# A change to a kernel

A Trainium2 kernel in raw Bass. Each change is traced through the code before it is run; then its result is given, and at the end why.

## The inputs

From the reference program:

~~~python
kernel_name = 'mk_perceiver_d2_seqx_r4_3bd6bf'
~~~

The reference program's inputs, by name, type and shape:

~~~text
x: float32 [1, 128, 256]
ctx_1024: float32 [1, 12544, 256]
mask_BxS2_bk0: bool [1, 12544]
L0_xattn_Wq: float32 [256, 1024]
L0_xattn_Wkv: float32 [256, 2048]
L0_xattn_Wo: float32 [1024, 256]
L0_xattn_bo: float32 [256]
L0_attn_alpha: float32 []
L0_attn_Wq: float32 [256, 256]
L0_attn_bq: float32 [256]
L0_attn_Wk: float32 [256, 256]
L0_attn_bk: float32 [256]
L0_attn_Wv: float32 [256, 256]
L0_attn_bv: float32 [256]
L0_attn_W_o: float32 [16, 16, 16]
L0_attn_Wfc: float32 [256, 256]
L0_attn_bfc: float32 [256]
L0_ffn_Wg: float32 [256, 8]
L0_ffn_bg: float32 [8]
L0_ffn_W1: float32 [8, 256, 512]
L0_ffn_b1: float32 [8, 512]
L0_ffn_W2: float32 [8, 512, 256]
L0_ffn_b2: float32 [8, 256]
L1_xattn_W: float32 [256, 256]
L1_xattn_b: float32 [256]
L1_attn_W_xproj: float32 [256, 96]
L1_attn_W_dt: float32 [64, 256]
L1_attn_b_dt: float32 [256]
L1_attn_A_log: float32 [256, 16]
L1_attn_D: float32 [256]
L1_ffn_gate_w: float32 [32, 256]
L1_ffn_gate_bias: float32 [32]
L1_ffn_expert_gate: float32 [32, 128, 256]
L1_ffn_expert_up: float32 [32, 128, 256]
L1_ffn_expert_down: float32 [32, 256, 128]
L1_ffn_shared_gate: float32 [256, 256]
L1_ffn_shared_up: float32 [256, 256]
L1_ffn_shared_down: float32 [256, 256]
~~~

## The kernel

This version passes the check below. Parts that the changes do not touch are left out, as marked.

~~~python
from contextlib import ExitStack
import concourse.bass as bass
from concourse import mybir
F32 = mybir.dt.float32
F32R = mybir.dt.float32r
BF16 = mybir.dt.bfloat16
I32 = mybir.dt.int32
U8 = mybir.dt.uint8
ALU = mybir.AluOpType
ACT = mybir.ActivationFunctionType
AX_X = mybir.AxisListType.X
P = 128
D = 256
KT = D // P
EPS = 1e-5
BIG = 1e30
NT = 7
CK = NT * P
HK = CK // 2
H0, DH0 = 16, 64
# ... lines 21 to 28 left out
def build(nc, t, out):
    with ExitStack() as top:
        def sb(name, shape, dt=F32, ctx=top):
            return ctx.enter_context(nc.sbuf_tensor(name, shape, dt))
        ps = top.enter_context(nc.psum_tensor("ps", [P, 8, 512], F32))
        named = {}
        def sem(name):
            if name not in named:
                named[name] = top.enter_context(nc.semaphore(name))
            return named[name]
# ... lines 39 to 44 left out
        def keep(name, shape, dt=F32):
            v[name] = sb(name, shape, dt)
            return v[name]
# ... lines 48 to 52 left out
        vare = keep("vare", [P, 1])
        minus_half = keep("minus_half", [P, 1])
        rstd = keep("rstd", [P, 1])
# ... lines 56 to 65 stand in the diff
        keep("zero", [P, 1])
        def norm_vector(dve, n):
            if n > 0:
# ... lines 69 to 73 left out
            nc.vector.tensor_scalar(xn[:, :], res[:, :], mv[:, 0:1], rstd[:, 0:1], ALU.subtract,
# ... lines 75 to 137 left out
    return ps[:, 0:2, :].rearrange("p b (m q) -> p (b m) q", q=P)
def stage_context(nc, t, sb, sem, link, ps, norms, v):
    norm_vector, norm_pool, norm_tensor = norms
# ... lines 141 to 149 stand in the diff
    PAIRS = H0 // 2
    V_AT = (0, 1, 2, 3, 4, 5, 7)
    v_steps = [u for u in range(steps - HG) if u % HG in V_AT]
    LG = 2 * KT
    later_at = [steps - 8, steps - 7, steps - 6, steps - 5, steps - 2, steps - 1]
    with ExitStack() as keep:
        U = sb("U", [P, H0, P], F32, keep)
        den = sb("den", [P, H0], F32, keep)
        rden = sb("rden", [P, H0], F32, keep)
        qh = sb("qh", [P, PAIRS, P], F32R, keep)
        ql = sb("ql", [P, PAIRS, P], F32R, keep)
        Kh = sb("Kh", [P, RING, CK], F32R, keep)
# ... lines 162 to 170 stand in the diff
        nmx = sb("nmx", [P, 1], F32, keep)
        al = sb("al", [P, 8], F32, keep)
        rs = sb("rs", [P, 8], F32, keep)
# ... lines 174 to 177 left out
        with ExitStack() as at_end:
            wo = sb("wo", [P, PAIRS, D], F32, at_end)
            oT = sb("oT", [P, PAIRS, P], F32, at_end)
        V0 = sb("V0", [P, NT, HG, P], F32R, keep)
        with ExitStack() as at_start:
            wq = sb("wq", [P, KT, W], F32, at_start)
            wk = sb("wk", [P, KT, W], F32, at_start)
# ... lines 185 to 197 stand in the diff
            return (p // 2) % RING, slice((p % 2) * HK, (p % 2 + 1) * HK)
        wx_first = Vraw[:, 0, :].rearrange("p (k n) -> p k n", k=KT)
        def v_high(g, i):
            return V[g % 2][:, i, :, 0:DH0]
        def v_low(g, i):
            return V[g % 2][:, i, :, DH0:P]
        def by_row(x):
            return x.rearrange("p t (s q) -> p s t q", s=2)
        def by_head(x):
            return x.rearrange("p (h c) -> p h c", c=DH0)
        with nc.Block() as block:
            @block.sync
            def _(sp):
                sp.dma_start(res[:, :], t["x"]).then_inc(sem("x_in"), 16)
                sp.dma_start(raw[:, :, :], t["ctxT"][0]).then_inc(sem("rawT_in"), 16)
# ... lines 213 to 220 left out
                sp.dma_start(v["bx"][:, :], t["bx"]).then_inc(sem("wx_early"), 16)
                sp.dma_start(v["brow"][:, :], t["brow"]).then_inc(sem("post_in"), 16)
                for c in range(1, chunks + 2):
# ... lines 224 to 237 stand in the diff
                    b = c % 2
                    pool.wait_ge(sem("rawT_in"), 16 * (c + 1))
                    if c >= 2:
                        pool.wait_ge(sem("piece_done"), H0 * (c - 1))
                    nc.gpsimd.tensor_copy(cTh[b][:, :, :], raw[:, :, :]).then_inc(sem("cT_split"), 1)
                    pool.wait_ge(sem("cT_split"), 2 * c + 1)
                    nc.gpsimd.tensor_tensor(cTl[b][:, :, :], raw[:, :, :], cTh[b][:, :, :].bitcast(F32),
                                            ALU.subtract).then_inc(sem("cT_split"), 1)
                def split_quarters(c):
                    b, quarter = c % 2, HK
                    pool.wait_ge(sem("rawT_in"), 16 * (c + 1))
                    pool.wait_ge(sem("piece_done"), H0 * (c - 1))
# ... lines 250 to 253 left out
                    ins.then_inc(sem("cT_split"), 1)
                    pool.wait_ge(sem("cT_split"), 2 * c + 1)
# ... lines 256 to 260 left out
                    ins.then_inc(sem("cT_split"), 1)
                def split_weight(w, high, low, arrived, split):
                    pool.wait_ge(sem(arrived), 32)
                    link(pool, nc.gpsimd.tensor_copy(high[:, :, right], w[:, :, right]), "pool_chain")
                    nc.gpsimd.tensor_tensor(low[:, :, right], w[:, :, right], high[:, :, right].bitcast(F32),
                                            ALU.subtract).then_inc(sem(split), 1)
                def split_values(j):
                    g, i = j // NT + 1, j % NT
                    pool.wait_ge(sem("vraw_ready"), j + 1)
                    if g == 1:
# ... lines 271 to 273 left out
                        pool.wait_ge(sem("wk_right"), 1)
                        pool.wait_ge(sem("wv_right"), 1)
                    else:
                        pool.wait_ge(sem("pv_done"), HG * (g - 1))
                    link(pool, nc.gpsimd.tensor_copy(v_high(g, i), by_head(Vraw[:, j % 2, :])), "pool_chain")
                    nc.gpsimd.tensor_tensor(v_low(g, i), by_head(Vraw[:, j % 2, :]), v_high(g, i).bitcast(F32),
                                            ALU.subtract).then_inc(sem("v_split"), 1)
                link(pool, nc.gpsimd.memset(v["zero"][:, :], 0.0), "pool_chain")
                link(pool, nc.gpsimd.memset(v["ident"][:, :], 0.0), "pool_chain")
                nc.gpsimd.affine_select(out=v["ident"][:, :], in_=v["ident"][:, :], compare_op=ALU.not_equal,
                                        fill=1.0, base=0, pattern=[[1, P]],
                                        channel_multiplier=-1).then_inc(sem("ident_ready"), 1)
# ... lines 286 to 288 left out
                split_weight(wk, wkh, wkl, "wk_in", "wk_right")
                pool.wait_ge(sem("wx_early"), 32)
                link(pool, nc.gpsimd.tensor_copy(v["d_wxh"][:, :, :], wx_first), "pool_chain")
                nc.gpsimd.tensor_tensor(v["d_wxl"][:, :, :], wx_first, v["d_wxh"][:, :, :].bitcast(F32),
                                        ALU.subtract).then_inc(sem("wx_split"), 1)
                split_context(1)
                link(pool, nc.gpsimd.memset(v["ones"][:, :], 1.0), "pool_chain")
                link(pool, nc.gpsimd.memset(v["hmask"][:, :], 1.0), "pool_chain")
                link(pool, nc.gpsimd.affine_select(out=v["hmask"][:, :], in_=v["hmask"][:, :], compare_op=ALU.is_ge,
                                                   fill=0.0, base=0, pattern=[[-DH1, HPT]],
# ... lines 299 to 313 stand in the diff
                nc.scalar.copy(cTh[0][:, :, :], raw[:, :, :]).then_inc(sem("cT_split"), 1)
                act.wait_ge(sem("wk_in"), 16)
                nc.scalar.copy(wkh[:, :, left], wk[:, :, left]).then_inc(sem("wk_left"), 1)
                act.wait_ge(sem("wv_in"), 16)
                nc.scalar.copy(wvh[:, :, left], wv[:, :, left]).then_inc(sem("wv_left"), 1)
                def high_parts(p):
                    act.wait_ge(sem("piece_done"), p + 1)
                    if p // 2 >= RING:
                        act.wait_ge(sem("scores_done"), p // 2 - RING + 1)
                    slot, cols = piece_of(p)
                    nc.scalar.copy(Kh[:, slot, cols], ps[:, piece_bank(p), 0:HK]).then_inc(sem("kh_ready"), 1)
                def exp_step(u):
                    par, h, b = (u // H0) % 2, u % H0, u % 8
                    act.wait_ge(sem("max_done"), u + 1)
                    if u >= 8:
# ... lines 329 to 335 stand in the diff
                    act.wait_ge(sem("wx_early"), 32)
                    m, cols = (G % LG) // 2, slice((G % 2) * HK, (G % 2 + 1) * HK)
                    nc.scalar.activation(v["d_kT"][G // LG][:, m, cols], ps[:, bank, 0:HK], ACT.Relu,
                                         bias=v["bx"][:, m:m + 1], scale=1.0).then_inc(sem("dkT_ready"), 1)
                for p in range(AHEAD):
                    high_parts(p)
                    if p == 1:
                        act.wait_ge(sem("q_done"), 1)
                        nc.scalar.activation(qh[:, :, :], q_ps(ps), ACT.Copy, scale=SCALE).then_inc(sem("qh_ready"), 1)
                for i in range(NT):
                    act.wait_ge(sem("v_done"), i + 1)
# ... lines 347 to 378 stand in the diff
                nc.vector.memset(den[:, :], 0.0)
                link(dve, nc.vector.memset(nm[:, :, :].rearrange("p a h -> p (a h)"), BIG), "post_chain")
                dve.wait_ge(sem("x_in"), 16)
                norm_vector(dve, 0)
                def low_parts(p):
                    dve.wait_ge(sem("kh_ready"), p + 1)
                    slot, cols = piece_of(p)
                    nc.vector.tensor_tensor(Kl[:, slot, cols], ps[:, piece_bank(p), 0:HK], Kh[:, slot, cols].bitcast(F32),
                                            ALU.subtract).then_inc(sem("kl_ready"), 1)
                def max_step(u):
                    par, h = (u // H0) % 2, u % H0
                    dve.wait_ge(sem("max_done"), u)
                    dve.wait_ge(sem("scores_done"), u // 2 + 1)
                    nc.vector.tensor_reduce(nmx[:, :], S[u % 2], mybir.AxisListType.XY, ALU.max,
                                            negate=True).then_inc(sem("chunk_max"), 1)
                    dve.wait_ge(sem("chunk_max"), u + 1)
                    nc.vector.tensor_scalar(nm[:, par, h:h + 1], nmx[:, :], nm[:, 1 - par, h:h + 1], None,
# ... lines 396 to 408 stand in the diff
                    dve.wait_ge(sem("u_added"), steps - H0 + h + 2)
                    nc.vector.reciprocal(rden[:, h:h + 2], den[:, h:h + 2])
                    link(dve, nc.vector.tensor_tensor(U[:, h:h + 2, 0:DH0], U[:, h:h + 2, 0:DH0], U[:, h:h + 2, DH0:P],
                                                      ALU.add), "post_chain")
                    nc.vector.tensor_tensor(U[:, h, :].rearrange("p (s c) -> p s c", s=2), U[:, h:h + 2, 0:DH0],
                                            rden[:, h:h + 2].unsqueeze(2).broadcast_to([P, 2, DH0]),
                                            ALU.mult).then_inc(sem("U_scaled"), 1)
                dve.wait_ge(sem("cT_split"), 1)
                nc.vector.tensor_tensor(cTl[0][:, :, :], raw[:, :, :], cTh[0][:, :, :].bitcast(F32),
                                        ALU.subtract).then_inc(sem("cT_split"), 1)
                dve.wait_ge(sem("wk_left"), 1)
                nc.vector.tensor_tensor(wkl[:, :, left], wk[:, :, left], wkh[:, :, left].bitcast(F32),
                                        ALU.subtract).then_inc(sem("wk_left"), 1)
                dve.wait_ge(sem("wv_left"), 1)
                nc.vector.tensor_tensor(wvl[:, :, left], wv[:, :, left], wvh[:, :, left].bitcast(F32),
                                        ALU.subtract).then_inc(sem("wv_left"), 1)
                for p in range(AHEAD):
                    low_parts(p)
                    if p == 1:
                        dve.wait_ge(sem("qh_ready"), 1)
                        nc.vector.scalar_tensor_tensor(ql[:, :, :], q_ps(ps), SCALE, qh[:, :, :].bitcast(F32), ALU.mult,
                                                       ALU.subtract).then_inc(sem("ql_ready"), 1)
                for i in range(NT):
                    dve.wait_ge(sem("first_vh"), i + 1)
                    nc.vector.tensor_tensor(v_low(0, i), by_head(ps[:, first_bank(i), :]), v_high(0, i).bitcast(F32),
                                            ALU.subtract).then_inc(sem("first_vl"), 1)
# ... lines 435 to 467 stand in the diff
                nc.vector.tensor_tensor(res[:, :], res[:, :], ps[:, 0, 0:D], ALU.add).then_inc(sem("res_ready"), 1)
            @block.tensor
            def _(pe):
# ... lines 471 to 474 left out
                def project_q():
                    pe.wait_ge(sem("wq_in"), 16)
                    for m in range(PAIRS):
# ... lines 478 to 481 left out
                def piece(p):
                    c, m, half, n = p // H0, (p % H0) // 2, p % 2, 0
                    for w, x in ((wkh, cTh[c % 2]), (wkh, cTl[c % 2]), (wkl, cTh[c % 2])):
                        if p % H0 == 0 and n == KT:
                            pe.wait_ge(sem("cT_split"), 2 * c + 2)
                        if p == 0 and n == 2 * KT:
                            pe.wait_ge(sem("wk_left"), 2)
                        for k in range(KT):
                            mm = nc.tensor.matmul(ps[:, piece_bank(p), 0:HK], w[:, k, m * P:(m + 1) * P],
                                                  x[:, k, half * HK:(half + 1) * HK],
                                                  start=(n == 0), stop=(n == 3 * KT - 1))
                            n += 1
                    mm.then_inc(sem("piece_done"), 1)
                def values(g, i, bank):
                    c, n = g // 2, 0
                    cols = (left, right)[g % 2]
                    for x, w in ((cTh[c % 2], wvh), (cTl[c % 2], wvh), (cTh[c % 2], wvl)):
                        for k in range(KT):
                            mm = nc.tensor.matmul(ps[:, bank, :], x[:, k, i * P:(i + 1) * P], w[:, k, cols],
                                                  start=(n == 0), stop=(n == 3 * KT - 1))
                            n += 1
                    mm.then_inc(sem("v_done"), 1)
                def scores(pair):
                    m, slot = pair % PAIRS, pair % RING
                    for half in range(2):
                        keys, n = slice(half * HK, (half + 1) * HK), 0
                        for w, x in ((qh, Kh), (qh, Kl), (ql, Kh)):
                            for s in range(2):
                                mm = nc.tensor.matmul(S[s][:, half, :], w[halves[s], m, :], x[halves[s], slot, keys],
                                                      start=(n == 0), stop=(n == 2))
# ... lines 512 to 535 stand in the diff
                def later_keys(G, bank):
                    c = chunks + G // LG
                    if G == 0:
                        pe.wait_ge(sem("wx_split"), 1)
                    if G % LG == 0:
                        pe.wait_ge(sem("cT_split"), 2 * c + 2)
                    if 0 < G < len(later_at):
                        pe.wait_ge(sem("dkT_ready"), G)
                    relu_keys(nc, v, G % LG, cTh[c % 2], cTl[c % 2], ps[:, bank, 0:HK]).then_inc(sem("dk_done"), 1)
                def turn_heads(pairs, bank):
                    pe.wait_ge(sem("U_scaled"), pairs[-1] + 1)
                    for i, m in enumerate(pairs):
                        mm = nc.tensor.transpose(ps[:, bank, i * P:(i + 1) * P], U[:, 2 * m, :], ident[:, :])
                    mm.then_inc(sem("heads_turned"), 1)
                def project(pairs):
                    for m in pairs:
                        mm = nc.tensor.matmul(ps[:, 0, 0:D], oT[:, m, :], wo[:, m, :], start=False,
                                              stop=(m == PAIRS - 1))
                    return mm
                pe.wait_ge(sem("cT_split"), 1)
                pe.wait_ge(sem("wk_left"), 1)
                piece(0)
                piece(1)
                project_q()
                piece(2)
                piece(3)
# ... lines 562 to 567 stand in the diff
                        pe.wait_ge(sem("kl_ready"), i + 2)
                    else:
                        pe.wait_ge(sem("first_vl"), i - 1)
                    values(0, i, first_bank(i))
# ... lines 572 to 645 stand in the diff
    norm_vector, norm_pool, norm_tensor = norms
    res, xnT = v["res"], v["xnT"]
# ... lines 648 to 651 left out
    with ExitStack() as own:
# ... lines 653 to 673 left out
        with nc.Block() as block:
# ... lines 675 to 745 left out
            def _(act):
                act.wait_ge(sem("logits1_done"), 1)
                nc.scalar.activation(sc[:, :], ps[:, 6, 0:E1], ACT.Exp, scale=-1.0).then_inc(sem("logits1_exp"), 1)
# ... lines 749 to 788 left out
def stage_scan(nc, t, sb, sem, link, ps, norms, v):
    norm_vector, norm_pool, norm_tensor = norms
    res, xn, xnT, ones, tri = v["res"], v["xn"], v["xnT"], v["ones"], v["tri"]
# ... lines 792 to 795 left out
    with ExitStack() as own:
# ... lines 797 to 819 left out
        with nc.Block() as block:
# ... lines 821 to 841 left out
            def _(act):
                act.wait_ge(sem("absz_ready"), 1)
                nc.scalar.activation(u[:, :], u[:, :], ACT.Exp, scale=-1.0).then_inc(sem("u_ready"), 1)
                act.wait_ge(sem("alog_in"), 16)
                nc.scalar.activation(ea[:, :], ea[:, :], ACT.Exp).then_inc(sem("ea_done"), 1)
# ... lines 847 to 851 left out
                for n in range(NB):
                    b = n % 2
                    act.wait_ge(sem("neg_ready"), n + 1)
                    nc.scalar.activation(inv[b][:, :], inv[b][:, :], ACT.Exp).then_inc(sem("inv_ready"), 1)
                    if n >= 2:
                        act.wait_ge(sem("y4_ready"), n - 1)
                    nc.scalar.activation(R[b][:, :], bank2(2 * b), ACT.Exp).then_inc(sem("R_ready"), 1)
            @block.vector
            def _(dve):
# ... lines 861 to 907 left out
                def outputs(n):
# ... lines 909 to 912 left out
                    nc.vector.tensor_reduce(y[:, n * BD:(n + 1) * BD], cn(la[n][:, :]), AX_X, ALU.add).then_inc(sem("y4_ready"), 1)
# ... lines 914 to 930 left out
            def _(pe):
# ... lines 932 to 959 left out
                def sums(n):
# ... lines 961 to 974 left out
def stage_relu_context(nc, t, sb, sem, link, ps, norms, v):
    norm_vector, norm_pool, norm_tensor = norms
    res, xnT, ident, wx, bx = v["res"], v["xnT"], v["ident"], v["wx"], v["bx"]
    chunks = t["ctxT"].shape[0]
# ... lines 979 to 990 left out
    with ExitStack() as own:
        raw, cTh, cTl, kT = v["d_raw"], v["d_cTh"], v["d_cTl"], v["d_kT"]
# ... lines 993 to 1003 left out
        prob = sb("d_prob", [P, 2, HK], F32, own)
# ... lines 1005 to 1009 left out
        nm = sb("d_nm", [P, 2], F32, own)
        nmx = sb("d_nmx", [P, 1], F32, own)
        al = sb("d_al", [P, 2], F32, own)
        rs = sb("d_rs", [P, 2], F32, own)
        S = ps[:, 2:4, 0:HK]
# ... lines 1015 to 1025 left out
        with nc.Block() as block:
            @block.sync
            def _(sp):
# ... lines 1029 to 1034 left out
                for C in range(4 + SKIP, chunks):
# ... lines 1036 to 1040 left out
                    sp.dma_start(raw[C % 2][:, :, :], t["ctxT"][C]).then_inc(sem(f"dctx_in{C % 2}"), 16)
# ... lines 1042 to 1044 left out
            def _(pool):
                def split_low(C):
                    pool.wait_ge(sem("dcTh_ready"), C + 1 - SKIP)
                    nc.gpsimd.tensor_tensor(cTl[C % 2][:, :, :], raw[C % 2][:, :, :], cTh[C % 2][:, :, :].bitcast(F32),
                                            ALU.subtract).then_inc(sem("dcTl_ready"), 1)
# ... lines 1050 to 1063 left out
            def _(act):
# ... lines 1065 to 1071 left out
                                         scale=1.0).then_inc(sem("dkT_ready"), 1)
# ... lines 1073 to 1080 left out
                def exp_step(c):
                    b = c % 2
                    act.wait_ge(sem("dmax_done"), c + 1)
                    act.wait_ge(sem("du_free"), max(c, 1))
                    nc.scalar.activation(al[:, b:b + 1], nm[:, 1 - b:2 - b], ACT.Exp, bias=nm[:, b:b + 1], scale=-1.0)
                    nc.scalar.activation(prob[:, :, :], Sm[:, :, :], ACT.Exp, bias=nm[:, b:b + 1], scale=1.0,
                                         accum_out=rs[:, b:b + 1]).then_inc(sem("dexp_done"), 1)
# ... lines 1088 to 1118 left out
                        dve.wait_ge(sem("dkT_ready"), KG * c + g + 1)
# ... lines 1120 to 1176 left out
            def _(pe):
                def turn_keys(c, n):
                    pe.wait_ge(sem("dkT_ready"), KG * (c + 1))
# ... lines 1180 to 1184 left out
                def scores(c):
                    halves = [slice(half * HK, (half + 1) * HK) for half in range(2)]
                    if c >= 1:
                        pe.wait_ge(sem("dmasked"), c)
                    for half, cols in enumerate(halves):
                        pe.wait_ge(sem("dkTh_ready"), KG * c + half + 3)
                        for q in (qh, ql):
                            for k in range(KT):
                                nc.tensor.matmul(S[:, half, :], q[:, k, :], kTh[:, k, cols],
                                                 start=(q is qh and k == 0), stop=False)
                    for half, cols in enumerate(halves):
                        pe.wait_ge(sem("dkTl_ready"), KG * c + half + 3)
                        for k in range(KT):
                            mm = nc.tensor.matmul(S[:, half, :], qh[:, k, :], kTl[:, k, cols], start=False,
                                                  stop=(k == KT - 1))
                    mm.then_inc(sem("ds_done"), 1)
                def weighted_sum(c):
                    b, n = c % 2, 0
                    pe.wait_ge(sem("du_free"), c + 1)
                    pe.wait_ge(sem("dkNl_ready"), NG * (c + 1))
                    pe.wait_ge(sem("dpTl_ready"), 2 * c + 2)
                    for p, x in ((pTh, kNh[b]), (pTh, kNl[b]), (pTl, kNh[b])):
                        for k in range(NT):
                            mm = nc.tensor.matmul(O, p[:, k * P:(k + 1) * P], x[:, k, :], start=(n == 0), stop=(n == 3 * NT - 1))
                            n += 1
                    mm.then_inc(sem("dpv_done"), 1)
                def keys(G):
                    C = G // KG
                    pe.wait_ge(sem("dkT_ready"), G - 1)
# ... lines 1214 to 1270 left out
def stage_mix0(nc, t, sb, sem, link, ps, norms, v):
    norm_vector, norm_pool, norm_tensor = norms
    res, xnT, ident = v["res"], v["xnT"], v["ident"]
    w1, w2, b1 = v["w1"], v["w2"], v["b1"]
    FT = F0 // P
    with ExitStack() as own:
# ... lines 1277 to 1287 left out
        with nc.Block() as block:
# ... lines 1289 to 1294 left out
            def _(pool):
# ... lines 1296 to 1299 left out
                nc.gpsimd.affine_select(out=v["below"][:, :, :], in_=v["below"][:, :, :], compare_op=ALU.is_gt,
                                        fill=0.0, base=0, pattern=[[1, E1], [-1, E1]],
                                        channel_multiplier=0).then_inc(sem("consts_ready"), 1)
# ... lines 1303 to 1318 left out
                dve.wait_ge(sem("consts_ready"), 2)
# ... lines 1320 to 1349 left out
            def _(act):
                def rectified(e):
# ... lines 1352 to 1354 left out
                    for f in range(FT):
                        ins = nc.scalar.activation(hT[e % 2][:, f, :], ps[:, e % 4, f * P:(f + 1) * P], ACT.Relu,
                                                   bias=b1[:, e * FT + f:e * FT + f + 1], scale=1.0)
# ... lines 1358 to 1402 left out
def stage_band(nc, t, sb, sem, link, ps, norms, v):
    norm_vector, norm_pool, norm_tensor = norms
    res, xnT, ident, ones, hmask = (v[n] for n in ("res", "xnT", "ident", "ones", "hmask"))
    SCALE = DH1 ** -0.5
    MAX_W, MIN_W = 120.0, 24.0
    with ExitStack() as own:
# ... lines 1409 to 1423 left out
        oT = sb("b_oT", [P, KT, P], F32, own)
# ... lines 1425 to 1460 left out
                dve.wait_ge(sem("consts_ready"), 1)
                dve.wait_ge(sem("band_in"), 96)
# ... lines 1463 to 1466 left out
                nc.vector.tensor_tensor(dist[:, :], v["disti"][:, 0, :], v["disti"][:, 1, :], ALU.max)
# ... lines 1468 to 1500 left out
                    nc.vector.tensor_tensor(wox[:, m, :, :], v["awo"][:, m, :].unsqueeze(1).broadcast_to([P, HPT, DH1]),
                                            hmask[:, :].unsqueeze(2).broadcast_to([P, HPT, DH1]),
                                            ALU.mult).then_inc(sem("wox_ready"), 1)
# ... lines 1504 to 1524 left out
                act.wait_ge(sem("band_in"), 96)
# ... lines 1526 to 1538 left out
                pe.wait_ge(sem("band_in"), 96)
# ... lines 1540 to 1549 left out
                nc.tensor.matmul(ps[:, 1, 0:D], ones[0:1, :], v["brow"][0:1, D:2 * D], start=True, stop=False)
                for k in range(KT):
                    mm = nc.tensor.matmul(ps[:, 1, 0:D], xnT[:, k, :], v["av"][:, k, :], start=False, stop=(k == KT - 1))
# ... lines 1553 to 1588 left out
                pe.wait_ge(sem("band_in"), 112)
                nc.tensor.matmul(ps[:, 1, 0:D], ones[0:1, :], v["brow"][0:1, 2 * D:3 * D], start=True, stop=False)
# ... lines 1591 to 1593 left out
def layout(inputs):
    import numpy as np
    a = {k: np.asarray(x) for k, x in inputs.items()}
    def rows(w):
# ... lines 1598 to 1644 left out
~~~

## The check

Each version is built for the chip and then run in the instruction-level simulator with its race detector on. The run must end, and the outputs must be finite and agree with the reference within bounds. A version can fail by a data race, a semaphore race, a deadlock, NaN or inf, wrong values, a read of memory that it has not written, or a refusal by the build. The simulator fills memory that was never written with NaN and refuses most reads of bytes that still belong to an earlier tile. The race detector takes semaphore waits and drains, with what follows from them, as order. Queue order serves between TensorE's matmuls and transposes, except in the row-tile case below; on another engine it does not order a compute instruction's write after an earlier compute instruction's read, whatever the distance. It also counts as data races, when nothing orders them, two engines on one PSUM bank and 32-partition quadrant, reads included; two matmuls from different row tiles of one tiling mode into one bank and quadrant; and two Pool instructions in which different Q7 cores both read or both write the same 16 partitions, the cores being counted from each operand's start partition. A wait on an engine's compute instruction covers its earlier compute instructions. Most reads of SBUF or PSUM bytes last written under another tensor's name are refused, padding included.

## Change 1, to the kernel above

~~~diff
--- before.py
+++ after.py
@@ -56,10 +56,12 @@
         ident = keep("ident", [P, P])
         keep("ones", [P, P])
         keep("hmask", [P, HPT])
-        keep("disti", [P, 2, P], I32)
+        raw = keep("raw", [P, KT, CK])
+        spread = raw[:, :, :].rearrange("p k n -> p (k n)")
+        v["disti"] = spread[:, 3 * KT * D:3 * KT * D + 2 * P].bitcast(I32).rearrange("p (a q) -> p a q", a=2)
         keep("brow", [1, 3 * D])
-        for name in ("aq", "ak", "av"):
-            keep(name, [P, KT, D])
+        for i, name in enumerate(("aq", "ak", "av")):
+            v[name] = spread[:, i * KT * D:(i + 1) * KT * D].rearrange("p (k n) -> p k n", k=KT)
         keep("awo", [P, KT, DH1])
         keep("abqk", [P, 2 * KT])
         keep("alpha", [P, 1])
@@ -141,9 +143,10 @@
     res, xnT, ident, ones = v["res"], v["xnT"], v["ident"], v["ones"]
     chunks = t["ctxT"].shape[0]
     steps = H0 * chunks
-    AHEAD = 4
+    AHEAD = 5
     RING = 2
     HG = 8
+    cycles = steps // 2
     SCALE = DH0 ** -0.5
     W = H0 * DH0
     WG = HG * DH0
@@ -162,9 +165,9 @@
         Kl = sb("Kl", [P, RING, CK], F32R, keep)
         cTh = [sb(f"cTh{i}", [P, KT, CK], F32R, keep) for i in range(2)]
         cTl = [sb(f"cTl{i}", [P, KT, CK], F32R, keep) for i in range(2)]
-        raw = sb("raw", [P, KT, CK], F32, keep)
+        raw = v["raw"]
         Vraw = sb("Vraw", [P, 2, WG], F32, keep)
-        prob = sb("prob", [P, 2, HK], F32, keep)
+        prob = [sb(f"prob{i}", [P, 2, HK], F32, keep) for i in range(2)]
         pT = [sb(f"pT{i}", [P, NT, 2, P], F32R, keep) for i in range(2)]
         osb = [v["xn"][:, i * P:(i + 1) * P] for i in range(2)]
         nm = sb("nm", [P, 2, H0], F32, keep)
@@ -185,13 +188,25 @@
             wv = sb("wv", [P, KT, W], F32, at_start)
         V = [V0, sb("V1", [P, NT, HG, P], F32R, keep)]
         S = [ps[:, 2 * i:2 * i + 2, 0:HK] for i in range(2)]
-        pT_ps = ps[:, 4:6, 0:HK].rearrange("p s (t q) -> p s t q", q=P // 2)
-        O_ps = ps[:, 4:6, HK:512]
-        OT_ps = ps[:, 6, 0:2 * P]
         halves = (slice(0, DH0), slice(DH0, P))
         left, right = slice(0, WG), slice(WG, W)
+        def banks(c):
+            return (4, 5) if c % 2 == 0 else (6, 7)
+        def turned_banks(u):
+            return banks(u // 2 + u % 2)
+        def turned(u):
+            first = turned_banks(u)[0]
+            return ps[:, first:first + 2, 0:HK].rearrange("p s (t q) -> p s t q", q=P // 2)
+        def value_bank(u):
+            return banks(u // 2)[0]
+        def sum_of(u):
+            bank = 5 if u == steps - 1 else banks(u // 2 + 1 - u % 2)[0]
+            return ps[:, bank, 0:2 * P]
+        def back_of(u):
+            odd = 1 if u >= steps - 2 else u % 2
+            return ps[:, 0:4, HK:512].rearrange("p (s a) n -> p a s n", a=2)[:, odd, :, :]
         def piece_bank(p):
-            return 4 + p % 4 if p < AHEAD else 7
+            return 4 + p % 4 if p < AHEAD else banks((p - AHEAD) // 2)[1]
         def first_bank(i):
             return (5, 6, 7, 6, 7, 6, 7)[i]
         def piece_of(p):
@@ -224,14 +239,16 @@
                     sp.wait_ge(sem("cT_split"), 2 * c)
                     sp.dma_start(raw[:, :, :], t["ctxT"][c % chunks]).then_inc(sem("rawT_in"), 16)
                     if c == 1:
-                        for name in ("aq", "ak", "av", "awo"):
-                            sp.dma_start(v[name][:, :, :], t[name]).then_inc(sem("band_in"), 16)
+                        sp.dma_start(v["awo"][:, :, :], t["awo"]).then_inc(sem("band_in"), 16)
                         sp.dma_start(v["abqk"][:, :], t["abqk"]).then_inc(sem("band_in"), 16)
                         sp.dma_start(v["alpha"][:, :], t["alpha"].partition_broadcast(P)).then_inc(sem("band_in"), 16)
                     if c == chunks:
                         sp.wait_ge(sem("pv_done"), steps - HG)
                         sp.wait_ge(sem("post_in"), 16)
                         sp.dma_start(wo[:, :, :], t["wo0"]).then_inc(sem("post_in"), 16)
+                sp.wait_ge(sem("cT_split"), 2 * (chunks + 2))
+                for name in ("aq", "ak", "av"):
+                    sp.dma_start(v[name], t[name]).then_inc(sem("band_in"), 16)
             @block.gpsimd
             def _(pool):
                 def split_context(c):
@@ -299,15 +316,16 @@
                                                    channel_multiplier=1), "pool_chain")
                 nc.gpsimd.affine_select(out=v["hmask"][:, :], in_=v["hmask"][:, :], compare_op=ALU.is_ge,
                                         fill=0.0, base=DH1 - 1, pattern=[[DH1, HPT]], channel_multiplier=-1)
-                nc.gpsimd.iota(v["disti"][:, 0, :], pattern=[[2, P]], base=0, channel_multiplier=-2)
-                nc.gpsimd.iota(v["disti"][:, 1, :], pattern=[[-2, P]], base=0,
-                               channel_multiplier=2).then_inc(sem("consts_ready"), 1)
                 for u in range(steps - HG):
                     if u in v_steps:
                         split_values(v_steps.index(u))
                     elif u % H0 == H0 - 2:
                         split_context(u // H0 + 2)
                 split_quarters(chunks + 1)
+                pool.wait_ge(sem("cT_split"), 2 * (chunks + 2))
+                nc.gpsimd.iota(v["disti"][:, 0, :], pattern=[[2, P]], base=0, channel_multiplier=-2)
+                nc.gpsimd.iota(v["disti"][:, 1, :], pattern=[[-2, P]], base=0,
+                               channel_multiplier=2).then_inc(sem("consts_ready"), 1)
             @block.scalar
             def _(act):
                 act.wait_ge(sem("rawT_in"), 16)
@@ -329,7 +347,7 @@
                         act.wait_ge(sem("u_added"), u - 7)
                     nc.scalar.activation(al[:, b:b + 1], nm[:, 1 - par, h:h + 1], ACT.Exp,
                                          bias=nm[:, par, h:h + 1], scale=-1.0)
-                    nc.scalar.activation(prob[:, :, :], S[u % 2], ACT.Exp, bias=nm[:, par, h:h + 1],
+                    nc.scalar.activation(prob[u % 2][:, :, :], S[u % 2], ACT.Exp, bias=nm[:, par, h:h + 1],
                                          scale=1.0, accum_out=rs[:, b:b + 1]).then_inc(sem("exp_done"), 1)
                 def later_keys(G, bank):
                     act.wait_ge(sem("dk_done"), G + 1)
@@ -347,32 +365,48 @@
                     nc.scalar.copy(v_high(0, i), by_head(ps[:, first_bank(i), :])).then_inc(sem("first_vh"), 1)
                     if i == 2:
                         exp_step(0)
-                for u in range(steps):
-                    act.wait_ge(sem("p_turned"), u + 1)
-                    nc.scalar.activation(by_row(pT[u % 2][:, :, 0, :]), pT_ps, ACT.Copy).then_inc(sem("pTh_ready"), 1)
-                    if u in v_steps:
-                        j = v_steps.index(u)
-                        act.wait_ge(sem("v_done"), NT + j + 1)
-                        if j == 0:
-                            act.wait_ge(sem("wx_split"), 1)
-                        if j >= 2:
-                            act.wait_ge(sem("v_split"), j - 1)
-                        nc.scalar.copy(Vraw[:, j % 2, :], ps[:, 6, :]).then_inc(sem("vraw_ready"), 1)
-                    if u in later_at:
-                        later_keys(later_at.index(u), 6)
-                    if u + 1 < steps:
-                        exp_step(u + 1)
-                    if u + AHEAD < steps:
-                        high_parts(u + AHEAD)
-                    if u == steps - 2:
-                        act.wait_ge(sem("heads_turned"), 1)
-                        nc.scalar.copy(oT[:, 0:4, :].rearrange("p m q -> p (m q)"), ps[:, 7, :]).then_inc(sem("oT_ready"), 1)
-                later_keys(6, 2)
+                exp_step(1)
+                def copy_values(u):
+                    j = v_steps.index(u)
+                    act.wait_ge(sem("v_done"), NT + j + 1)
+                    if j == 0:
+                        act.wait_ge(sem("wx_split"), 1)
+                    if j >= 2:
+                        act.wait_ge(sem("v_split"), j - 1)
+                    nc.scalar.copy(Vraw[:, j % 2, :], ps[:, value_bank(u), :]).then_inc(sem("vraw_ready"), 1)
+                for c in range(cycles):
+                    e, o = 2 * c, 2 * c + 1
+                    act.wait_ge(sem("p_turned"), e + 1)
+                    for i, rows in enumerate(halves):
+                        nc.scalar.activation(pT[0][:, :, 0, rows], turned(e)[:, i, :, :],
+                                             ACT.Copy).then_inc(sem("pTh_ready"), 1)
+                    act.wait_ge(sem("p_turned"), o + 1)
+                    nc.scalar.activation(by_row(pT[1][:, :, 0, :]), turned(o), ACT.Copy).then_inc(sem("pTh_ready"), 1)
+                    if e in v_steps:
+                        copy_values(e)
+                    if e in later_at:
+                        later_keys(later_at.index(e), value_bank(e))
+                    if e + AHEAD < steps:
+                        high_parts(e + AHEAD)
+                    if e + 2 < steps:
+                        exp_step(e + 2)
+                    if o in v_steps:
+                        copy_values(o)
+                    if o in later_at:
+                        if c == cycles - 1:
+                            act.wait_ge(sem("heads_turned"), 1)
+                            nc.scalar.copy(oT[:, 0:4, :].rearrange("p m q -> p (m q)"), ps[:, 7, :]).then_inc(sem("oT_ready"), 1)
+                        later_keys(later_at.index(o), value_bank(o))
+                    if o + 2 < steps:
+                        exp_step(o + 2)
+                    if o + AHEAD < steps:
+                        high_parts(o + AHEAD)
+                later_keys(6, 4)
                 act.wait_ge(sem("heads_turned"), 2)
                 nc.scalar.copy(oT[:, 4:7, :].rearrange("p m q -> p (m q)"), ps[:, 7, 0:3 * P]).then_inc(sem("oT_ready"), 1)
-                later_keys(7, 3)
+                later_keys(7, 6)
                 act.wait_ge(sem("heads_turned"), 3)
-                nc.scalar.copy(oT[:, 7, :], ps[:, 4, 0:P]).then_inc(sem("oT_ready"), 1)
+                nc.scalar.copy(oT[:, 7, :], ps[:, 5, 0:P]).then_inc(sem("oT_ready"), 1)
             @block.vector
             def _(dve):
                 nc.vector.memset(U[:, :, :].rearrange("p h c -> p (h c)"), 0.0)
@@ -396,13 +430,13 @@
                                             ALU.min).then_inc(sem("max_done"), 1)
                 def add_parts(u):
                     dve.wait_ge(sem("pv_done"), u + 1)
-                    nc.vector.tensor_reduce(osb[u % 2], OT_ps.rearrange("p (a q) -> p q a", a=2), AX_X,
+                    nc.vector.tensor_reduce(osb[u % 2], sum_of(u).rearrange("p (a q) -> p q a", a=2), AX_X,
                                             ALU.add).then_inc(sem("o_added"), 1)
                 def update_sums(u):
                     h, b = u % H0, u % 8
-                    dve.wait_ge(sem("p_turned"), u + 4)
+                    dve.wait_ge(sem("p_turned"), u + 4 - u % 2 if u < steps - 2 else u + 3)
                     sums = U[:, h, :].rearrange("p (s c) -> p s c", s=2)
-                    nc.vector.scalar_tensor_tensor(sums, sums, al[:, b:b + 1], O_ps,
+                    nc.vector.scalar_tensor_tensor(sums, sums, al[:, b:b + 1], back_of(u),
                                                    ALU.mult, ALU.add).then_inc(sem("u_added"), 1)
                 def scale_sums(m):
                     h = 2 * m
@@ -435,33 +469,41 @@
                     if i == 1:
                         max_step(0)
                 max_step(1)
-                for u in range(steps):
+                def add_denominator(u):
                     h, b = u % H0, u % 8
-                    if 1 <= u and u - 1 + AHEAD < steps:
-                        low_parts(u - 1 + AHEAD)
-                    dve.wait_ge(sem("pTh_ready"), u + 1)
-                    nc.vector.tensor_tensor(by_row(pT[u % 2][:, :, 1, :]), pT_ps,
-                                            by_row(pT[u % 2][:, :, 0, :]).bitcast(F32), ALU.subtract).then_inc(sem("pTl_ready"), 1)
-                    if u % 2 == 1 and u + 1 < steps:
-                        max_step(u + 1)
-                    if u >= 3:
-                        update_sums(u - 3)
-                    if u == steps - 1:
-                        update_sums(u - 2)
                     if u >= H0:
                         dve.wait_ge(sem("u_added"), u - H0 + 1)
                     nc.vector.tensor_scalar(den[:, h:h + 1], den[:, h:h + 1], al[:, b:b + 1],
                                             rs[:, b:b + 1], ALU.mult, ALU.add)
-                    if u % 2 == 1 and u + 2 < steps:
-                        max_step(u + 2)
-                    if u >= 1:
-                        add_parts(u - 1)
-                    if u >= steps - H0 + 4 and u % 2 == 0:
-                        scale_sums((u - (steps - H0) - 4) // 2)
-                    if u == steps - 1:
-                        scale_sums(PAIRS - 2)
+                for c in range(cycles):
+                    e, o = 2 * c, 2 * c + 1
+                    if c >= 1:
+                        add_parts(o - 2)
+                        if o - 2 + AHEAD < steps:
+                            low_parts(o - 2 + AHEAD)
+                    for i, rows in enumerate(halves):
+                        dve.wait_ge(sem("pTh_ready"), 3 * c + i + 1)
+                        nc.vector.tensor_tensor(pT[0][:, :, 1, rows], turned(e)[:, i, :, :],
+                                                pT[0][:, :, 0, rows].bitcast(F32), ALU.subtract).then_inc(sem("pTl_ready"), 1)
+                    add_denominator(e)
+                    if c >= 1:
+                        update_sums(e - 2)
+                        update_sums(o - 2)
+                    dve.wait_ge(sem("pTh_ready"), 3 * c + 3)
+                    nc.vector.tensor_tensor(by_row(pT[1][:, :, 1, :]), turned(o),
+                                            by_row(pT[1][:, :, 0, :]).bitcast(F32), ALU.subtract).then_inc(sem("pTl_ready"), 1)
+                    if e + 2 < steps:
+                        max_step(e + 2)
+                    if e + AHEAD < steps:
+                        low_parts(e + AHEAD)
+                    if o + 2 < steps:
+                        max_step(o + 2)
+                    add_denominator(o)
+                    add_parts(e)
+                    if o - 2 > steps - H0:
+                        scale_sums((o - 3 - (steps - H0)) // 2)
+                add_parts(steps - 1)
                 update_sums(steps - 2)
-                add_parts(steps - 1)
                 update_sums(steps - 1)
                 scale_sums(PAIRS - 1)
                 dve.wait_ge(sem("y0_done"), 1)
@@ -512,24 +554,20 @@
                             n += 1
                     mm.then_inc(sem("scores_done"), 1)
                 def turn_sums(u):
-                    if u >= steps - 3:
+                    if u >= steps - 2:
                         pe.wait_ge(sem("o_added"), u + 1)
                     for s, rows in enumerate(halves):
-                        mm = nc.tensor.transpose(O_ps[:, s, :], osb[u % 2][rows, :], ident[rows, rows])
+                        mm = nc.tensor.transpose(back_of(u)[:, s, :], osb[u % 2][rows, :], ident[rows, rows])
                     return mm
                 def weighted_sum(u):
                     h, g = u % H0, u // HG
-                    if u == steps - 1:
-                        pe.wait_ge(sem("pTl_ready"), u + 1)
-                    if u >= 1 and (u == steps - 1 or not (u + 1 in v_steps or u + 1 in later_at)):
-                        pe.wait_ge(sem("o_added"), u)
                     if h % HG == 0:
                         if g == 0:
                             pe.wait_ge(sem("first_vl"), NT)
                         else:
                             pe.wait_ge(sem("v_split"), NT * g)
                     for k in range(NT):
-                        mm = nc.tensor.matmul(OT_ps, V[g % 2][:, k, h % HG, :],
+                        mm = nc.tensor.matmul(sum_of(u), V[g % 2][:, k, h % HG, :],
                                               pT[u % 2][:, k, :, :].rearrange("p a q -> p (a q)"),
                                               start=(k == 0), stop=(k == NT - 1))
                     mm.then_inc(sem("pv_done"), 1)
@@ -562,6 +600,7 @@
                 pe.wait_ge(sem("ql_ready"), 1)
                 pe.wait_ge(sem("kl_ready"), 2)
                 scores(0)
+                piece(4)
                 pe.wait_ge(sem("wv_left"), 2)
                 for i in range(NT):
                     if i < 3:
@@ -572,74 +611,93 @@
                 pe.wait_ge(sem("kl_ready"), AHEAD)
                 pe.wait_ge(sem("first_vl"), 1)
                 pe.wait_ge(sem("wv_right"), 1)
-                for u in range(steps):
-                    h, g = u % H0, u // HG
-                    pe.wait_ge(sem("exp_done"), u + 1)
-                    if u >= 4:
-                        pe.wait_ge(sem("u_added"), u - 3)
-                    elif u >= 1:
-                        pe.wait_ge(sem("pTl_ready"), u)
+                def turn(u):
                     for k in range(NT):
-                        for s, rows in enumerate(halves):
-                            mm = nc.tensor.transpose(pT_ps[:, s, k, :],
-                                                     prob[:, :, :].rearrange("p a n -> p (a n)")[rows, k * P:(k + 1) * P],
+                        for i, rows in enumerate(halves):
+                            mm = nc.tensor.transpose(turned(u)[:, i, k, :],
+                                                     prob[u % 2][:, :, :].rearrange("p a n -> p (a n)")[rows, k * P:(k + 1) * P],
                                                      ident[rows, rows])
-                    if u >= 3:
-                        mm = turn_sums(u - 3)
+                    if u >= 2 and u % 2 == 1:
+                        turn_sums(u - 3)
+                        mm = turn_sums(u - 2)
                     mm.then_inc(sem("p_turned"), 1)
-                    if u % 2 == 1 and u + 1 < steps:
-                        scores((u + 1) // 2)
-                    if u in v_steps:
-                        j = v_steps.index(u)
-                        gn, i = g + 1, V_AT.index(u % HG)
-                        if j == 0:
-                            pe.wait_ge(sem("first_vl"), NT)
-                        if u >= 2:
-                            pe.wait_ge(sem("o_added"), u - 1)
-                        if gn % 2 == 0 and i == 0:
-                            pe.wait_ge(sem("cT_split"), gn + 2)
-                        values(gn, i, 6)
-                    if u in later_at:
-                        pe.wait_ge(sem("o_added"), u - 1)
-                        pe.wait_ge(sem("vraw_ready"), len(v_steps))
-                        later_keys(later_at.index(u), 6)
-                    p = u + AHEAD
-                    if p < steps:
-                        if p == AHEAD:
-                            pe.wait_ge(sem("first_vl"), NT)
-                        pe.wait_ge(sem("kl_ready"), p)
-                        if p == H0 // 2:
-                            pe.wait_ge(sem("wk_right"), 1)
-                        piece(p)
-                    if u >= 1:
-                        if u in v_steps:
-                            pe.wait_ge(sem("vraw_ready"), v_steps.index(u) + 1)
-                        if u in later_at:
-                            pe.wait_ge(sem("dkT_ready"), later_at.index(u) + 1)
-                        if u == steps - 1:
-                            pe.wait_ge(sem("u_added"), u - 2)
-                            turn_sums(u - 2).then_inc(sem("p_turned"), 1)
-                        weighted_sum(u - 1)
-                    if u == steps - 1:
-                        pe.wait_ge(sem("consts_ready"), 1)
-                        pe.wait_ge(sem("post_in"), 32)
-                        nc.tensor.matmul(ps[:, 0, 0:D], ones[0:1, :], v["brow"][0:1, 0:D], start=True, stop=False)
-                        pe.wait_ge(sem("oT_ready"), 1)
-                        project(range(0, 4))
-                        later_keys(6, 2)
-                    if u == steps - 3:
+                def next_values(u):
+                    j, gn, i = v_steps.index(u), u // HG + 1, V_AT.index(u % HG)
+                    if gn % 2 == 0 and i == 0:
+                        pe.wait_ge(sem("cT_split"), gn + 2)
+                    values(gn, i, value_bank(u))
+                def next_piece(p):
+                    if p == H0 // 2:
+                        pe.wait_ge(sem("wk_right"), 1)
+                    piece(p)
+                for c in range(cycles):
+                    e, o = 2 * c, 2 * c + 1
+                    pe.wait_ge(sem("exp_done"), e + 1)
+                    if c >= 1:
+                        pe.wait_ge(sem("o_added"), e - 1)
+                    turn(e)
+                    pe.wait_ge(sem("exp_done"), o + 1)
+                    if c + 1 < cycles:
+                        scores(c + 1)
+                    if c == 0:
+                        pe.wait_ge(sem("first_vl"), NT)
+                    elif o - 2 + AHEAD < steps:
+                        pe.wait_ge(sem("kl_ready"), o - 2 + AHEAD + 1)
+                    else:
                         pe.wait_ge(sem("kl_ready"), steps)
-                        turn_heads((0, 1, 2, 3), 7)
+                        pe.wait_ge(sem("o_added"), o - 1)
+                    turn(o)
+                    if c == cycles - 1:
+                        break
+                    if e in v_steps:
+                        pe.wait_ge(sem("pTl_ready"), 3 * c + 1)
+                        next_values(e)
+                    if e in later_at:
+                        pe.wait_ge(sem("pTl_ready"), 3 * c + 1)
+                        later_keys(later_at.index(e), value_bank(e))
+                    if e + AHEAD < steps:
+                        pe.wait_ge(sem("pTl_ready"), 3 * c + 2)
+                        next_piece(e + AHEAD)
+                    pe.wait_ge(sem("pTl_ready"), 3 * c + 3)
+                    weighted_sum(e)
+                    if o in v_steps:
+                        if e in v_steps:
+                            pe.wait_ge(sem("vraw_ready"), v_steps.index(e) + 1)
+                        next_values(o)
+                    if o in later_at:
+                        later_keys(later_at.index(o), value_bank(o))
+                    if o + AHEAD < steps:
+                        pe.wait_ge(sem("kl_ready"), o + AHEAD)
+                        next_piece(o + AHEAD)
+                    if o in v_steps:
+                        pe.wait_ge(sem("vraw_ready"), v_steps.index(o) + 1)
+                    if o in later_at:
+                        pe.wait_ge(sem("dkT_ready"), later_at.index(o) + 1)
+                    weighted_sum(o)
+                pe.wait_ge(sem("pTl_ready"), 3 * cycles - 2)
+                later_keys(4, value_bank(steps - 2))
+                pe.wait_ge(sem("pTl_ready"), 3 * cycles - 1)
+                turn_heads((0, 1, 2, 3), 7)
+                pe.wait_ge(sem("pTl_ready"), 3 * cycles)
+                weighted_sum(steps - 2)
+                weighted_sum(steps - 1)
+                later_keys(5, value_bank(steps - 1))
                 pe.wait_ge(sem("u_added"), steps - 2)
                 turn_sums(steps - 2).then_inc(sem("p_turned"), 1)
-                weighted_sum(steps - 1)
+                pe.wait_ge(sem("consts_ready"), 1)
+                pe.wait_ge(sem("post_in"), 32)
+                nc.tensor.matmul(ps[:, 0, 0:D], ones[0:1, :], v["brow"][0:1, 0:D], start=True, stop=False)
+                pe.wait_ge(sem("oT_ready"), 1)
+                project(range(0, 4))
+                later_keys(6, 4)
                 turn_heads((4, 5, 6), 7)
-                later_keys(7, 3)
                 pe.wait_ge(sem("u_added"), steps - 1)
                 turn_sums(steps - 1).then_inc(sem("p_turned"), 1)
+                pe.wait_ge(sem("dkT_ready"), 6)
+                later_keys(7, 6)
                 pe.wait_ge(sem("oT_ready"), 2)
                 project(range(4, 7))
-                turn_heads((7,), 4)
+                turn_heads((7,), 5)
                 pe.wait_ge(sem("oT_ready"), 3)
                 project((7,)).then_inc(sem("y0_done"), 1)
 def stage_mix1(nc, t, sb, sem, link, ps, norms, v):
~~~

### Trace

1. Hunks, in order.
- `keep`: `raw` (7168 B per partition) moves to the top; `disti`, `aq`, `ak`, `av` become views of it.
- Constants: AHEAD 4 to 5; `cycles`.
- `prob` becomes two buffers.
- Bank map: new `turned`, `value_bank`, `sum_of`, `back_of`; `piece_bank` changed.
- SP: `aq/ak/av` load last. Pool: iotas move last.
- ACT, DVE, PE: loops over pairs of steps; `pTh_ready` and `pTl_ready` rise by 3 per cycle; new tail.

2. Views. The `aq/ak/av` views take columns 0..1535 and `disti` takes 1536..1791; `raw` has 2*896 = 1792. Exact fit, with every writer and reader under the name `raw`. The top level loses 1024+6144 B and gains 7168 B. The context stage drops 7168 B and adds 3584 B for `prob`, so space shrinks.

3. Is `raw` still being read when those views are written? SP and Pool both wait `cT_split >= 2*(chunks+2)`. Two increments for each of contexts 0..chunks+1 give exactly that, so every split is finished. `band_in` receives awo, abqk, alpha and three more: 96, as band awaits. PE's `consts_ready` wait needs only Pool progress, and no cycle forms. The `ones` and `hmask` writes precede that increment on Pool.

4. Bank map for even c: `turned(e)` 4,5; `turned(o)` 6,7; values 4; pieces e+5 and o+5 both 5; `sum_of(e)` 6; `sum_of(o)` 4. Odd c swaps the pairs. `back_of`: even u banks 0,2; odd u banks 1,3, columns 448..511. Row tile 0 writes only 0,1 and row tile 64 only 2,3, in `scores` and `turn_sums` alike; in `turned`, tile i always has bank first+i. No cross-row-tile bank appears.

5. Start. `piece(4)` goes to bank 4, where piece 0 was; `kl_ready >= 2` precedes it. `high_parts(4)` overwrites Kh slot 0 and waits `scores_done >= 1`; `low_parts(4)` follows through `kh_ready`. First values use bank 5,6,7 after `kl_ready` 2,3,4. `turn(0)` into 4,5 has `kl_ready 5` and `first_vl 1`; `turn(1)` into 6,7 has `first_vl 7`.

6. Middle trip, c=6, e=12, o=13. `turn(12)` writes 4,5. Their last contents were `turned(11)`, covered by `pTl_ready 18`, and `sum_of(10)` in 4, covered by `o_added >= 11`. `scores(7)` needs 16 low pieces: cycle 5 waited `kl_ready >= 16`. `turn(13)` writes 6,7, last holding `sum_of(11)` and piece 16. The wait `kl_ready >= 17` is met by `low_parts(16)`, issued after `add_parts(11)` on DVE, so both reads are covered.

7. Same trip, after the turns. Values(12) enter bank 4 after `pTl_ready >= 19`, the first half-subtraction, while DVE may read bank 5: different banks. Piece 17 enters 5 after 20. `weighted_sum(12)` enters 6 after 21. Values(13) enter 4 after Vraw for 12 is copied. Piece 18 enters 5 after `kl_ready >= 18`, which is piece 17's low part. `weighted_sum(13)` enters 4 after its `vraw_ready`. In the steps 6,7 of a group only the odd one copies values, and `turned(e)` was already read.

8. Could DVE's `back_of` read collide with ACT's exp in banks 0..3? In cycle 6 `turn(13)` issues sums 10 and 11 after `exp_done 14`. `update_sums(10)` and `(11)` wait `p_turned` 14 and 14. `max_step(14)` comes after them on DVE, and ACT's exp(14) waits its `max_done`. Then `max_step(15)` reads banks 2,3 while exp(14) reads 0,1. PE's next `scores` waits both exps. Each pairing is ordered; at c=0 no sums exist.

9. SBUF reuse. exp(14) rewrites prob[0] after ACT has waited `p_turned 14`. pT writes follow `p_turned` of a turn issued after the weighted sums that read it; the Trainium skill states that matmuls complete in program order. `osb[0]` is rewritten by `add_parts(12)` after `p_turned 14`, which covers `turn_sums(10)`. `osb[1]` follows one cycle later.

10. Same-engine DVE dependencies: den and U of step u need step u-16. `add_denominator` waits `u_added >= u-15`; `update_sums(u-16)` was issued after that earlier denominator, so both are covered. The al and rs slots mod 8 wait `u_added >= u-7`.

11. Does the earlier piece 16 read cTh[1] too soon? Its first term has no own wait. It now runs at o=11, after `weighted_sum(8)` waited `v_split >= 7`; Pool issued `split_context(1)` before any value split. Piece 32, at o=27, is covered by v_split 21 after `split_context(2)`. No gap.

12. K ring: piece 18 belongs to pair 9, slot 1; `high_parts(18)` waits `scores_done >= 8`, meaning pair 7, which used slot 1, is scored in cycle 6. PE reaches it before needing piece 18's result, so no cycle forms.

13. Last cycle (odd c): `turned(e)` 6,7, `turned(o)` 4,5. Keys 4 enter 6 after the first pTl, heads 0..3 enter 7 after the second. Sums go to 4 and 5 after the third. Keys 5 enter 6 after `dkT_ready 5`. `turn_sums(steps-2)` uses banks 1,3 after `u_added >= steps-2`, and bank 0 is then free for the output group. Keys 6 enter 4 after `o_added >= steps-1`. Heads 4..6 enter 7 after `oT_ready 1`. `turn_sums(steps-1)` reuses 1,3 after `u_added >= steps-1`. Keys 7 enter 6 after `dkT_ready 6`. Head 7 enters 5 after `U_scaled 8`, past `add_parts(steps-1)`.

14. Bank 0's accumulation: only the brow matmul has start=True there. Forcing `back_of` odd for the last two steps keeps their transposes away from it. The group stays whole.

15. Tail counts: `p_turned` reaches steps, +1, +2, matching `u+3` for the last two. `scale_sums` runs m=0 at o=steps-13 through m=6 at steps-1, then 7; U_scaled 4, 7 and 8 are reachable. ACT's order keys4, oT, keys5, keys6, oT, keys7, oT matches PE's issue without a circle.

16. Weighing: no fault on the printed lines. The riskiest new access is the DVE read of `back_of` inside the score banks, closed by `max_step` following `update_sums` and by `exp_step` waiting `max_done`. Left-out uses of the new views remain unseen. The forecast is a pass.

Verdict before the run: it passes the check (chance of passing: 85 in 100).

### Result

The version failed with a semaphore race.

~~~text
SemaphoreRace: Activation (I-17970) waits for semaphore $108 band_in >= 96, which can be met by SP (I-101) (incremented it to 64), SP (I-102) (incremented it to 80), SP (I-103) (incremented it to 96) and also by SP (I-102) (incremented it to 80), SP (I-103) (incremented it to 96), SP (I-17863) (incremented it to 112): on hardware the wait may pass after either.
~~~

## Trying a fix

The message names Activation's wait `band_in >= 96`. SP I-101, I-102 and I-103 raise the count to 64, 80 and 96: after `awo`, `abqk` and `alpha` (48), they match the new tail loads of `aq`, `ak` and `av`. SP I-17863, likely in the band stage's left-out SP code, raises it to 112. Since 48 + 16 from I-102, I-103 and I-17863 is also 96, the wait may pass without I-101. The change moved these loads behind SP's last `cT_split` wait, and SP then ends without awaiting them; issue order on SP does not order their completions. The repair must order the seventh increment after the first six. Waiting for all 96 at SP's tail does that for every reader in the band stage. Pool's moved `consts_ready` increment comes from an engine instruction and needs no such wait.

~~~diff
--- before.py
+++ after.py
@@ -250,4 +250,5 @@
                 for name in ("aq", "ak", "av"):
                     sp.dma_start(v[name], t[name]).then_inc(sem("band_in"), 16)
+                sp.wait_ge(sem("band_in"), 96)
             @block.gpsimd
             def _(pool):
~~~

Six loads of 16 make exactly 96, and SP issues I-17863 only after the new wait, so that increment is ordered after all six. The three band waits on 96 then have one way to be met. SP waits only for loads already issued, so no circle forms, and no space changes. What remains is a second fault that this message hid, in the new pair loops or in left-out readers of the views. Chance of passing: 86 in 100.

The patched version passed the check.

The run confirms that SP's wait for 96 removes the reported race and that no second fault shows in the simulator; the patched version was not run on a chip. The patch cures the fault and keeps the moved loads. It gives up letting SP leave this stage while they are in flight. A wait just before I-17863 would also do, but its line is left out, and its place in the band stage was a guess. The text before the run says that the repair must order the seventh increment after the first six. That is too strict: ordering it after the three waits on 96 would also be safe.

## Why change 1 failed

For equal increments such as these, a wait for at least a count tolerates an uncounted increment only if that increment is ordered after the wait, or after the increments that the wait counted. The race message applies this rule. Before the change, all six loads were issued at `c == 1`, ahead of later `rawT_in` loads that Pool awaits. The printed lines do not settle what ordered their increments before the seventh. The Trainium skill's page "DMA: Bandwidth & Descriptors" states the same hazard for the chip: DMAs in flight that share a semaphore can fill a wait early.

The trace in hindsight. Step 3 went wrong. It says "`band_in` receives awo, abqk, alpha and three more: 96, as band awaits", and closes on a matching total. It assumed that nothing else could raise the semaphore before that wait passes.

The printed band stage also holds `pe.wait_ge(sem("band_in"), 112)`, which the step never mentions. A value of 112 needs a seventh DMA increment. The question was then what orders the seventh after the first six, or after the waits on 96.

The same step checked when the new writes to `raw` may begin, but for the end of the three loads it only matched a total. Step 16 then named the `back_of` read as the riskiest access and did not weigh the moved loads. The patched version adds the one order that step 3 took for granted.

To carry over. When DMA loads are moved to the end of a queue's program, list every wait value of their semaphore. If one exceeds their total, find what orders the next increment after the lower wait, or after the increments that this wait counts.
